# A change to a kernel

A Trainium2 kernel in raw Bass. Each change is traced through the code before it is run; then its result is given, and at the end why.

## The inputs

From the reference program:

~~~python
kernel_name = 'mk_hybrid_d2_jaxref_r8_63cb43'
~~~

The reference program's inputs, by name, type and shape:

~~~text
L0_attn_a_x: float32 [4, 256, 256]
L0_attn_a_Wq: float32 [256, 256]
L0_attn_a_bq: float32 [256]
L0_attn_a_Wk: float32 [256, 256]
L0_attn_a_bk: float32 [256]
L0_attn_a_Wv: float32 [256, 256]
L0_attn_a_bv: float32 [256]
L0_attn_a_Wo: float32 [256, 256]
L0_attn_a_bo: float32 [256]
L0_attn_b_Wq: float32 [256, 256]
L0_attn_b_bq: float32 [256]
L0_attn_b_Wk: float32 [16, 256]
L0_attn_b_bk: float32 [16]
L0_attn_b_Wv: float32 [16, 256]
L0_attn_b_bv: float32 [16]
L0_attn_b_Wo: float32 [256, 256]
L0_attn_b_bo: float32 [256]
L0_ffn_weight: float32 [256, 256]
L0_ffn_bias: float32 [256]
L0_ffn_ln_gamma: float32 [256]
L0_ffn_ln_beta: float32 [256]
L1_attn_a_Wq: float32 [256, 256]
L1_attn_a_Wkv: float32 [256, 64]
L1_attn_a_Wk: float32 [64, 256]
L1_attn_a_Wv: float32 [64, 256]
L1_attn_a_Wo: float32 [256, 256]
L1_attn_b_W_qkvz: float32 [256, 12288]
L1_attn_b_W_ba: float32 [256, 64]
L1_attn_b_conv_weight: float32 [8192, 4]
L1_attn_b_A_log: float32 [32]
L1_attn_b_dt_bias: float32 [32]
L1_attn_b_norm_weight: float32 [128]
L1_attn_b_W_out: float32 [4096, 256]
L1_ffn_gate_w: float32 [16, 256]
L1_ffn_w_gate: float32 [16, 256, 176]
L1_ffn_w_up: float32 [16, 256, 176]
L1_ffn_w_down: float32 [16, 176, 256]
L1_ffn_sw_gate: float32 [256, 352]
L1_ffn_sw_up: float32 [256, 352]
L1_ffn_sw_down: float32 [352, 256]
~~~

## The kernel

This version passes the check below. Parts that the changes do not touch are left out, as marked.

~~~python
from contextlib import ExitStack, contextmanager
import numpy as np
import concourse.bass as bass
from concourse import mybir
ALU = mybir.AluOpType
ACT = mybir.ActivationFunctionType
F32 = mybir.dt.float32
U32 = mybir.dt.uint32
I32 = mybir.dt.int32
AX = mybir.AxisListType.X
P = 128
SEQS, SEQ_LEN, DM = 4, 256, 256
TILES = SEQS * SEQ_LEN // P
HEADS, HD = 16, 16
EXPERTS, TOPK, CAP, INTER, SHARED = 16, 4, 128, 176, 352
CHUNK = 88
# ... lines 17 to 22 stand in the diff
        "ident": row == col,
        "incl": row <= col,
        "excl": row < col,
        "after": row > col,
        "ones": np.ones((P, P)),
        "block16": row // HD == col // HD,
        "head8": row // HD == np.arange(8)[None, :],
        "iota": np.broadcast_to(np.arange(EXPERTS), (P, EXPERTS)),
# ... lines 31 to 36 stand in the diff
        query = row + half * P
        seen = key[:, : (half + 1) * P]
        parts[f"strict{half}"] = np.where(seen < query, 0.0, NEG)
        window = (seen <= query) & ((query - seen < 128) | (seen < 16))
        parts[f"window{half}"] = np.where(window, 0.0, NEG)
    for level in range(FIRST_LEVEL, LEVELS):
        size = 1 << level
        pair = (row // (2 * size) == col // (2 * size)) & (row // size != col // size)
# ... lines 45 to 50 left out
    return np.concatenate([np.asarray(p, np.float32) for p in parts.values()], axis=1), at
# ... lines 52 to 67 left out
def stage(nc, *names):
    with ExitStack() as ctx:
        sems = [ctx.enter_context(nc.semaphore(n)) for n in names]
        with nc.Block() as block:
            yield (block, *sems)
        numbers = sorted(s.num for s in sems)
        start = 0
        for i, n in enumerate(numbers):
            if i + 1 == len(numbers) or numbers[i + 1] != n + 1:
                nc.sync.sem_clear(range(numbers[start], n + 1))
                start = i + 1
        nc.all_engine_barrier()
# ... lines 80 to 86 left out
class Chip:
    def __init__(self, nc, ctx, const_at, weight_at, row_at):
        def sb(name, shape):
            return ctx.enter_context(nc.sbuf_tensor(name, shape, F32))
        self.resid = sb("resid", [P, TILES, DM])
        self.normed = sb("normed", [P, TILES, DM])
        self.normed_t = sb("normed_t", [P, 2, TILES * P])
        self.ternary = sb("ternary", [P, 2, DM])
        self.consts = sb("consts", [P, max(b for _, b in const_at.values())])
        self.weights = sb("weights", [P, max(b for _, b in weight_at.values())])
        self.latent_up = sb("latent_up", [64, 2 * DM])
        self.rows = sb("rows", [1, max(b for _, b in row_at.values())])
# ... lines 99 to 109 stand in the diff
    def weight(self, name, halves=True):
        a, b = self.weight_at[name]
        w = self.weights[:, a:b]
        return w.rearrange("p (k n) -> p k n", k=2) if halves else w
    def row(self, name):
        a, b = self.row_at[name]
        return self.rows[0:1, a:b]
    def one_row(self):
        a, _ = self.const_at["ones"]
        return self.consts[0:1, a:a + P]
def spread(column, shape):
    return column.unsqueeze(column.ndim).to_broadcast(shape)
def rsqrt(dve, own, y, x, work):
    own(dve.tensor_scalar(work.bitcast(I32), x.bitcast(I32), 1, None, ALU.logical_shift_right))
    own(dve.tensor_scalar(y.bitcast(I32), work.bitcast(I32), -1.0, float(0x5F3759DF), ALU.mult, ALU.add))
    for _ in range(3):
# ... lines 126 to 157 stand in the diff
            return ctx.enter_context(nc.sbuf_tensor(f"tern_{name}_{c.part}", shape, F32))
        sums, scale, below = sb("abs_sums", [P, 1]), sb("tern_scale", [P, 1]), sb("below", [P, 2 * DM])
        w = c.weight("ffn_w", halves=False)
        flat = c.ternary[:, :, :].rearrange("p k n -> p (k n)")
        total = c.psum[:, 0, 0:1]
        with stage(nc, "own_dve", "sums_ready", "total_ready") as (block, own_dve, sums_ready, total_ready):
            @block.vector
            def _(dve):
                own = OwnResults(dve, own_dve)
                dve.wait_ge(c.background, c.background_total)
                dve.reduce_sum(sums[:, :], w, AX, apply_absolute_value=True).then_inc(sums_ready, 1)
                dve.wait_ge(total_ready, 1)
                own(dve.tensor_scalar(scale[:, :], total, 1.0 / (DM * DM), 1e-5, ALU.mult, ALU.add))
                own(dve.reciprocal(scale[:, :], scale[:, :]))
                own(dve.tensor_scalar(below[:, :], w, scale[:, 0:1], -0.5, ALU.mult, ALU.is_lt))
                own(dve.tensor_scalar(flat, w, scale[:, 0:1], 0.5, ALU.mult, ALU.is_gt))
                own(dve.tensor_tensor(flat, flat, below[:, :], ALU.subtract))
            @block.tensor
            def _(pe):
                pe.wait_ge(sums_ready, 1)
                pe.matmul(total, c.const("ones"), sums[:, :], start=True, stop=True).then_inc(total_ready, 1)
def normalise(nc, c, affine=False):
    with ExitStack() as ctx:
        def sb(name, shape):
            return ctx.enter_context(nc.sbuf_tensor(f"norm_{name}_{c.part}", shape, F32))
        stats, mean_var, rstd = sb("stats", [P, TILES, 6]), sb("mean_var", [P, TILES, 2]), sb("rstd", [P, TILES])
        var, work = sb("var_eps", [P, TILES]), sb("rsqrt_work", [P, TILES])
        with stage(nc, "own_dve", "tile_normed", "pair_turned", "all_copied") as (
                block, own_dve, tile_normed, pair_turned, all_copied):
# ... lines 187 to 207 left out
            def _(pe):
                for t in range(TILES):
                    pe.wait_ge(tile_normed, t + 1)
                    for k in range(2):
                        ins = pe.transpose(c.psum[:, 2 * (t // 4) + k, (t % 4) * P:(t % 4 + 1) * P],
                                           c.normed[:, t, k * P:(k + 1) * P], c.const("ident"))
                    ins.then_inc(pair_turned, 1)
            @block.scalar
            def _(act):
                for half in range(2):
                    act.wait_ge(pair_turned, 4 * half + 4)
                    for k in range(2):
                        dst = c.normed_t[:, k, half * 512:(half + 1) * 512]
                        src = c.psum[:, 2 * half + k, :]
                        if affine:
                            ins = act.activation(dst, src, ACT.Identity, scale=c.weight("gamma", False)[:, k:k + 1],
                                                 bias=c.weight("beta", False)[:, k:k + 1])
                        else:
                            ins = act.activation(dst, src, ACT.Copy)
                        ins.then_inc(all_copied, 1)
# ... lines 228 to 230 left out
        ins = pe.matmul(out, act_t[:, k, tile * P:(tile + 1) * P], w[:, k, :],
                        start=(k == 0), stop=(k == halves - 1 and bias is None))
    if bias is not None:
        ins = pe.matmul(out, one_row, bias, start=False, stop=True)
    return ins
def ternary_ffn(nc, c):
    with stage(nc, "tile_ready", "tile_added") as (block, tile_ready, tile_added):
        @block.tensor
        def _(pe):
            for t in range(TILES):
                token_major(pe, c.psum[:, t, 0:DM], c.normed_t, c.ternary, c.row("ffn_b"),
                            c.one_row(), t).then_inc(tile_ready, 1)
        @block.vector
        def _(dve):
            for t in range(TILES):
                dve.wait_ge(tile_ready, t + 1)
                dve.tensor_tensor(c.resid[:, t, :], c.psum[:, t, 0:DM], c.resid[:, t, :],
                                  ALU.add).then_inc(tile_added, 1)
def linear_attention(nc, c):
    with ExitStack() as ctx:
        def sb(name, shape):
            return ctx.enter_context(nc.sbuf_tensor(f"lin_{name}_{c.part}", shape, F32))
# ... lines 253 to 259 left out
        ps = c.psum
        with stage(nc, "own_dve", "q_ready", "k_ready", "v_ready", "q_copied", "k_copied", "v_copied",
# ... lines 262 to 332 left out
            def _(act):
                def copy_q(s):
# ... lines 335 to 337 left out
                    for half in range(2):
                        act.activation(q_t[:, s % 2, half, :], ps[:, 0, half * 256:(half + 1) * 256], ACT.Relu,
                                       bias=c.weight("a_bq", False)[:, half:half + 1]).then_inc(q_copied, 1)
                def copy_v(s):
# ... lines 342 to 344 left out
                    act.activation(v_one[:, s % 2, :, :, 0:128], ps[:, 2, :].rearrange("p (t h n) -> p t h n", t=2, h=2),
                                   ACT.Copy).then_inc(v_copied, 1)
                copy_q(0)
                act.wait_ge(own_dve, 1)
                copy_v(0)
                for s in range(SEQS):
# ... lines 351 to 355 left out
                    act.activation(out_t[:, :, :].rearrange("p h n -> p (h n)"), ps[:, 6, :],
                                   ACT.Copy).then_inc(turned_copied, 1)
# ... lines 358 to 360 left out
            def _(dve):
# ... lines 362 to 370 left out
                for s in range(SEQS):
# ... lines 372 to 404 left out
                    dve.tensor_tensor(c.resid[:, 2 * s:2 * s + 2, :], ps[:, 7, :].rearrange("p (t n) -> p t n", t=2),
                                      c.resid[:, 2 * s:2 * s + 2, :], ALU.add).then_inc(added, 1)
def softmax_attention(nc, c, kind):
# ... lines 408 to 410 left out
    DEPTH = 4
# ... lines 412 to 415 left out
    with ExitStack() as ctx:
        def sb(name, shape):
            return ctx.enter_context(nc.sbuf_tensor(f"soft_{name}_{c.part}", shape, F32))
# ... lines 419 to 423 left out
        top, shift, total, scale = (sb(n, [P, DEPTH, 8]) for n in ("top", "shift", "total", "scale"))
        out, out_t = sb("attn_out", [P, TILES, DM]), sb("attn_out_t", [P, 2, TILES * P])
        ps = c.psum
# ... lines 427 to 431 left out
        with stage(nc, "bank_ready", "act_copied", "dve_copied", "latent_ready", "latent_copied",
# ... lines 433 to 436 left out
            def _(pool):
                pool.wait_ge(act_copied, len(jobs))
                for g in range(2):
                    spread_keys(pool, g).then_inc(k_spread, 1)
# ... lines 441 to 474 left out
            def _(act):
                if latent:
                    for n in range(2):
                        act.wait_ge(latent_ready, n + 1)
                        act.activation(lat_t[:, n * 512:(n + 1) * 512], ps[0:64, 6 + n, :],
                                       ACT.Copy).then_inc(latent_copied, 1)
                for j, (dst, half, n) in enumerate(jobs):
                    act.wait_ge(bank_ready, j + 1)
                    to = (k_t if dst else q_t)[:, half, n * 512:(n + 1) * 512]
# ... lines 484 to 490 left out
            def _(dve):
                for t in range(0, TILES, 2):
                    dve.wait_ge(bank_ready, len(jobs) + t + 2)
                    dve.tensor_copy(v[:, t:t + 2, :], ps[:, 4 + (t // 2) % 2, :].rearrange("p (t n) -> p t n", t=2)
                                    ).then_inc(dve_copied, 1)
        with stage(nc, "own_dve", "own_act", "k_spread", "scores_ready", "masked_ready", "shift_ready",
# ... lines 497 to 500 left out
            def _(pool):
                for g in range(2, 2 * SEQS):
                    pool.wait_ge(scores_ready, 3 * (g - 1))
                    spread_keys(pool, g).then_inc(k_spread, 1)
# ... lines 505 to 545 left out
            def _(dve):
# ... lines 547 to 567 left out
                def scale_values(u):
# ... lines 569 to 573 left out
                    dve.tensor_tensor(out[:, 2 * s + tt, col:col + nh * HD].rearrange("p (h d) -> p h d", d=HD),
                                      ps[:, 6 + u % 2, 0:nh * HD].rearrange("p (h d) -> p h d", d=HD),
                                      spread(scale[:, u % DEPTH, 0:nh], [P, nh, HD]), ALU.mult).then_inc(values_scaled, 1)
# ... lines 577 to 584 left out
            def _(act):
                for u, (s, half, tt, h0, nh, nk) in enumerate(units):
                    act.wait_ge(shift_ready, u + 1)
                    if u >= 2:
                        act.wait_ge(probs_turned, u - 1)
                    if u >= DEPTH:
                        act.wait_ge(values_scaled, u - DEPTH + 1)
                    w = nk * P
                    for h in range(nh):
                        ins = act.activation(probs[:, u % 2, h * w:(h + 1) * w], masked[:, u % 2, h * w:(h + 1) * w],
                                             ACT.Exp, scale=0.25, bias=shift[:, u % DEPTH, h:h + 1],
                                             accum_out=total[:, u % DEPTH, h:h + 1])
                    ins.then_inc(probs_ready, 1)
        with stage(nc, "turned", "turned_copied", "proj_ready", "added") as (
                block, turned, turned_copied, proj_ready, added):
            @block.tensor
            def _(pe):
                for q in range(4):
                    half, n = divmod(q, 2)
                    for i in range(4):
                        t = 4 * n + i
                        ins = pe.transpose(ps[:, q, i * P:(i + 1) * P], out[:, t, half * P:(half + 1) * P],
                                           c.const("ident"))
                    ins.then_inc(turned, 1)
                pe.wait_ge(turned_copied, 4)
                for t in range(TILES):
                    token_major(pe, ps[:, 4 + t // 2, (t % 2) * DM:(t % 2 + 1) * DM], out_t, c.weight(kind + "_wo"),
                                None if latent else c.row("b_bo"), c.one_row(), t).then_inc(proj_ready, 1)
            @block.scalar
            def _(act):
                for q in range(4):
                    half, n = divmod(q, 2)
                    act.wait_ge(turned, q + 1)
                    act.activation(out_t[:, half, n * 512:(n + 1) * 512], ps[:, q, :], ACT.Copy).then_inc(turned_copied, 1)
            @block.vector
            def _(dve):
                for t in range(0, TILES, 2):
# ... lines 622 to 636 stand in the diff
            sp.dma_start(w_gu[:, e % DEEP, :, :], expert_gu[e].rearrange("(k p) n -> p k n", p=P)).then_inc(sem, 16)
            sp.dma_start(w_down[:, e % DEEP, :, :], expert_down[e].rearrange("(k p) n -> p k n", p=CHUNK)).then_inc(sem, 16)
        with ExitStack() as router:
            def rt(name, shape, dt=F32):
                return router.enter_context(nc.sbuf_tensor(f"moe_{name}_{c.part}", shape, dt))
            logits, stat = rt("logits", [P, TILES, EXPERTS]), rt("stat", [P, TILES])
            best, index = rt("best", [P, TILES, 8]), rt("index", [P, TILES, 8], U32)
# ... lines 644 to 651 stand in the diff
                        load_expert(sp, e, w_loaded)
                    sp.wait_ge(w_loaded, 32 * DEEP)
                @block.tensor
                def _(pe):
                    for t in range(TILES):
                        ins = token_major(pe, ps[:, 0, t * EXPERTS:(t + 1) * EXPERTS], c.normed_t,
                                          c.weight("gate_w"), None, None, t)
                    ins.then_inc(logits_ready, 1)
                    pe.wait_ge(picks_ready, 1)
                    flat = picks[:, :, :].rearrange("p t e -> p (t e)")
                    pe.matmul(ps[:, 1, 0:P], c.const("excl"), flat, start=True, stop=True)
                    pe.matmul(ps[:, 2, 0:P], c.const("ones"), flat, start=True, stop=True).then_inc(ranks_ready, 1)
                @block.scalar
# ... lines 665 to 670 stand in the diff
                    raw = ps[:, 0, 0:P].rearrange("p (t e) -> p t e", t=TILES)
                    full_shape = [P, TILES, EXPERTS]
                    dve.wait_ge(logits_ready, 1)
                    own(dve.reduce_max(stat[:, :], raw, AX))
                    dve.tensor_tensor(logits[:, :, :], raw, spread(stat[:, :], full_shape), ALU.subtract).then_inc(shifted, 1)
                    dve.wait_ge(exp_done, 1)
# ... lines 677 to 683 left out
                        ins = dve.max_index(index[:, t, :], best[:, t, :], logits[:, t, :])
                    own(ins)
                    own(dve.tensor_copy(index_f[:, :, :], index[:, :, :]))
                    own(dve.reduce_sum(stat[:, :], best[:, :, 0:TOPK], AX))
                    own(dve.tensor_scalar(stat[:, :], stat[:, :], 1e-20, None, ALU.add))
# ... lines 689 to 694 stand in the diff
                    own(dve.tensor_tensor(picks[:, :, :], picks[:, :, :], chosen[2][:, :, :], ALU.add))
                    dve.tensor_tensor(picks[:, :, :], picks[:, :, :], chosen[3][:, :, :], ALU.add).then_inc(picks_ready, 1)
                    own(dve.memset(before[:, 0, :], 0.0))
                    dve.wait_ge(ranks_ready, 1)
                    for t in range(1, TILES):
                        own(dve.tensor_tensor(before[:, t, :], ps[:, 2, (t - 1) * EXPERTS:t * EXPERTS],
                                              before[:, t - 1, :], ALU.add))
                    own(dve.tensor_tensor(before[:, :, :], ps[:, 1, 0:P].rearrange("p (t e) -> p t e", t=TILES),
                                          before[:, :, :], ALU.add))
                    for k in range(TOPK):
                        own(dve.tensor_tensor(held[:, :, :], chosen[k][:, :, :], before[:, :, :], ALU.mult))
                        own(dve.reduce_sum(rank[:, :], held[:, :, :], AX))
                        own(dve.tensor_scalar(full[:, :], rank[:, :], float(CAP), None, ALU.is_ge))
                        own(dve.scalar_tensor_tensor(out=spot[:, :], in0=index_f[:, :, k], scalar=float(CAP),
# ... lines 709 to 765 stand in the diff
                    pe.wait_ge(queue_loaded[e % RING], 16 * (e // RING + 1))
# ... lines 767 to 773 stand in the diff
                    e, w = j - TILES, width[j]
                    if j >= 2:
                        pe.wait_ge(mid_ready, j - 1)
                    if e >= 0:
                        pe.wait_ge(queue_copied, e + 1)
                        if e >= DEEP:
                            pe.wait_ge(w_loaded[e % DEEP], 32 * (e // DEEP))
# ... lines 781 to 795 left out
                def down(j):
# ... lines 797 to 800 left out
                    if e >= 2:
                        pe.wait_ge(out_copied, e - 1)
# ... lines 803 to 805 left out
                    ins.then_inc(down_ready, 1)
# ... lines 807 to 816 left out
            def _(act):
                for j in range(jobs + 3):
                    if TILES <= j + 1 < jobs:
                        e = j + 1 - TILES
                        act.wait_ge(queue_turned, e + 1)
                        if e >= 2:
                            act.wait_ge(gu_ready, TILES + e - 1)
                        act.activation(queue_t[:, e % 2, :, :].rearrange("p k n -> p (k n)"), ps[:, 7, 0:DM],
                                       ACT.Copy).then_inc(queue_copied, 1)
                    if j < jobs:
# ... lines 827 to 830 left out
                        act.activation(tanh[:, j % 2, 0:w], ps[:, 2 * (j % 2), 0:w], ACT.Tanh,
                                       scale=0.5).then_inc(tanh_ready, 1)
                    if 1 <= j <= jobs:
                        m = j - 1
                        act.wait_ge(mid_turned, m + 1)
                        if m >= 2:
                            act.wait_ge(down_ready, m - 1)
                        n = width[m] // CHUNK
                        act.activation(mid_t[:, m % 2, 0:n, :].rearrange("p i n -> p (i n)"), ps[0:CHUNK, 4, 0:n * P],
                                       ACT.Copy).then_inc(mid_copied, 1)
                    e = j - 3 - TILES
                    if e >= 0:
# ... lines 843 to 853 stand in the diff
                for j in range(jobs + 2):
                    if j < jobs:
                        w = width[j]
                        dve.wait_ge(tanh_ready, j + 1)
                        if j >= 2:
                            dve.wait_ge(mid_turned, j - 1)
                        own(dve.scalar_tensor_tensor(out=tanh[:, j % 2, 0:w], in0=tanh[:, j % 2, 0:w], scalar=1.0,
                                                     in1=ps[:, 2 * (j % 2), 0:w], op0=ALU.add, op1=ALU.mult))
                        dve.tensor_tensor(mid[:, j % 2, 0:w], ps[:, 2 * (j % 2) + 1, 0:w], tanh[:, j % 2, 0:w],
                                          ALU.mult).then_inc(mid_ready, 1)
                    if 2 <= j < TILES + 2:
                        t = j - 2
# ... lines 866 to 881 stand in the diff
        def sb(name, shape):
            return ctx.enter_context(nc.sbuf_tensor(f"gates_{name}_{c.part}", shape, F32))
        wide = [P, TILES, V_HEADS]
        beta, neg, u, s, s2, q, sp, g = (sb(n, wide) for n in ("g_beta", "g_neg", "g_u", "g_s", "g_s2", "g_q", "g_sp", "g_g"))
        upto, behind, rate = sb("g_upto", wide), sb("g_behind", wide), sb("g_rate", [P, V_HEADS])
        ps = c.psum
# ... lines 888 to 890 left out
        with stage(nc, "own_dve", "raw_ready", "args_ready", "exps_ready", "g_ready", "sums_ready", "sums_exp") as (
                block, own_dve, raw_ready, args_ready, exps_ready, g_ready, sums_ready, sums_exp):
            @block.tensor
            def _(pe):
                for t in range(TILES):
                    token_major(pe, ps[:, 0, t * 64:(t + 1) * 64], c.normed_t, c.weight("w_ba"), c.row("dt_bias"),
                                c.one_row(), t)
                pe.matmul(ps[:, 1, 0:V_HEADS], c.one_row(), c.row("a_log"), start=True, stop=True).then_inc(raw_ready, 1)
                pe.wait_ge(g_ready, 1)
                pe.matmul(ps[:, 2, 0:256], c.const("incl"), flat(g), start=True, stop=True)
                pe.matmul(ps[:, 3, 0:256], c.const("after"), flat(g), start=True, stop=True).then_inc(sums_ready, 1)
            @block.scalar
            def _(act):
                act.wait_ge(args_ready, 2)
                act.activation(beta[:, :, :], beta[:, :, :], ACT.Exp).then_inc(exps_ready, 1)
                act.activation(u[:, :, :], neg[:, :, :], ACT.Exp).then_inc(exps_ready, 1)
                act.activation(rate[:, :], ps[:, 1, 0:V_HEADS], ACT.Exp).then_inc(exps_ready, 1)
                act.wait_ge(sums_ready, 1)
                act.activation(flat(upto), ps[:, 2, 0:256], ACT.Exp).then_inc(sums_exp, 1)
                act.activation(flat(behind), ps[:, 3, 0:256], ACT.Exp).then_inc(sums_exp, 1)
# ... lines 911 to 940 left out
def gated_delta(nc, c, qkvz, conv, w_out, block_rows):
    BETA, G, UPTO, BEHIND = range(4)
    Q, K = 0, 1
    ident, incl, after = c.const("ident"), c.const("incl"), c.const("after")
    a, _ = c.const_at["incl"]
    causal = c.consts[:, a:a + 2 * P]
    ps = c.psum
# ... lines 948 to 966 left out
    with ExitStack() as ctx:
        def sb(name, shape):
            return ctx.enter_context(nc.sbuf_tensor(f"gd_{name}_{c.part}", shape, F32))
# ... lines 970 to 1010 left out
            def _(sp):
                load_qkv(sp, 0, first_loaded)
                load_taps(sp, 0, first_loaded)
                load_z(sp, 0, first_loaded)
                sp.wait_ge(first_loaded, 48)
            @block.vector
            def _(dve):
                dve.memset(raw[:, :, :, 0:TAPS - 1], 0.0).then_inc(cleared, 1)
                dve.memset(solved[:, :, :], 0.0).then_inc(cleared, 1)
                dve.memset(m[:, :, :, :], 0.0).then_inc(cleared, 1)
                dve.wait_ge(cleared, 3)
                diagonal = solved[:, :, :].rearrange("p c j -> p (c j)")[:, 0:BLOCK * BLOCK:BLOCK + 1]
                dve.memset(diagonal, 1.0).then_inc(cleared, 1)
        def step(head, front, back, tail):
            following = head + 1
            with stage(nc, "own_dve", "w_loaded", "wo_loaded", "gate_copied", "proj_ready", "raw_copied", "z_ready",
# ... lines 1027 to 1046 left out
                def _(sp):
                    if back:
                        for b in range(P // BLOCK):
                            rows = slice(b * BLOCK, (b + 1) * BLOCK)
                            sp.dma_start(block_rows[0, rows, :, :].rearrange("c j i -> j c i"),
                                         a_t[rows, :, :, rows].rearrange("j v t i -> j (v t) i")).then_inc(blocks_out, 16)
# ... lines 1053 to 1060 left out
                        for b in range(P // BLOCK):
                            rows = slice(b * BLOCK, (b + 1) * BLOCK)
# ... lines 1063 to 1082 left out
                    if n:
                        sp.wait_ge(w_loaded, 16 * n)
# ... lines 1085 to 1261 left out
                def _(act):
# ... lines 1263 to 1268 left out
                    def half_tanh(b):
# ... lines 1270 to 1272 left out
                        act.activation(fm[:, b, :], mixed[:, b % 2, :, :].rearrange("p s n -> p (s n)"), ACT.Tanh,
                                       scale=0.5).then_inc(conv_tanh_done, 1)
# ... lines 1275 to 1280 left out
                    def copy_m(level, g):
# ... lines 1282 to 1285 left out
                        act.activation(half_blocks(m[:, v, 4 * half:4 * half + 4, :], level, 0),
                                       half_blocks(four(g % 2), level, 0), ACT.Copy, scale=-1.0).then_inc(m_copied, 1)
# ... lines 1288 to 1297 left out
                    def copy_core(v):
# ... lines 1299 to 1301 left out
                        act.activation(core_t[:, v, :].rearrange("p (t n) -> p t n", n=P), two(2 * v), ACT.Copy,
                                       scale=c.weight("norm_w", False)[:, 0:1]).then_inc(core_copied, 1)
# ... lines 1304 to 1308 left out
                    if back:
                        for b in range(2):
                            act.activation(fm_back[:, b, :].rearrange("p (s n) -> p s n", n=P), each(fm[:, b, :].rearrange(
                                "p (t n) -> p t n", n=P), 1), ACT.Copy).then_inc(fm_handed, 1)
# ... lines 1313 to 1340 left out
                    if front:
                        act.wait_ge(k_turned, 1)
                        act.activation(k_tm[:, :, :], two(6), ACT.Copy).then_inc(k_copied, 1)
# ... lines 1344 to 1357 left out
                    if back:
                        for v in range(2):
                            act.wait_ge(state_ready, v + 1)
                            act.activation(state[:, v, :, :], four(2 + v), ACT.Copy).then_inc(state_copied, 1)
# ... lines 1362 to 1365 left out
                            act.activation(each(core[:, v, :, :], 0), four(v), ACT.Copy).then_inc(o0_copied, 1)
# ... lines 1367 to 1395 left out
                def _(dve):
                    own = OwnResults(dve, own_dve)
                    def solve_blocks():
                        dve.wait_ge(blocks_in, 16)
                        for i in range(1, BLOCK):
                            row = blocks[:, 0:i, i].unsqueeze(1).to_broadcast([P, i, i])
# ... lines 1402 to 1409 left out
                    def tap(b, n):
                        to = mixed[:, b % 2, :, :]
# ... lines 1412 to 1423 left out
                    def silu(b):
                        dve.wait_ge(conv_tanh_done, b + 1)
                        dve.scalar_tensor_tensor(out=fm[:, b, :], in0=fm[:, b, :], scalar=1.0,
                                                 in1=mixed[:, b % 2, :, :].rearrange("p s n -> p (s n)"),
                                                 op0=ALU.add, op1=ALU.mult).then_inc(fm_ready, 1)
                    def z_silu_of(q):
                        dve.wait_ge(z_tanh, q + 1)
                        zq = z_silu[:, 2 * q:2 * q + 2, :].rearrange("p t n -> p (t n)")
                        dve.scalar_tensor_tensor(out=zq, in0=zq, scalar=1.0, in1=ps[:, 4 + q, :],
                                                 op0=ALU.add, op1=ALU.mult).then_inc(z_done, 1)
                    def norm_columns():
                        dve.wait_ge(norms_ready, 4)
                        dve.tensor_scalar(flat2(norm2), ps[:, 4, 0:2 * TILES], 4e-6, None, ALU.add).then_inc(scalars_ready, 1)
# ... lines 1437 to 1453 left out
                    def mask_gram(i):
                        q = gram_order[i]
                        dve.wait_ge(gram_ready, i + 1)
                        dve.tensor_tensor(gram[:, 2 * q:2 * q + 2, :, :].rearrange("p t b n -> p t (b n)"),
                                          ps[:, 4 + q, :].rearrange("p (t n) -> p t n", t=2),
                                          causal.unsqueeze(1).to_broadcast([P, 2, 2 * P]), ALU.mult).then_inc(gram_masked, 1)
# ... lines 1460 to 1487 left out
                    if front:
                        dve.tensor_copy(gate[:, :, :, :].rearrange("p k t v -> p (k t v)"),
                                        all_gates[:, bass.ds(following * 64, 64)]).then_inc(gate_copied, 1)
# ... lines 1491 to 1498 left out
                    if tail:
                        for q in range(4):
                            dve.wait_ge(proj_out, q + 1)
                            to = c.resid[:, 2 * q:2 * q + 2, :].rearrange("p t n -> p (t n)")
                            dve.tensor_tensor(to, ps[:, q, :], to, ALU.add).then_inc(added, 1)
# ... lines 1504 to 1565 left out
                    if back:
                        for v in range(2):
                            dve.wait_ge(o1_ready, v + 1)
                            dve.tensor_tensor(each(core[:, v, :, :], 1), four(v), q_state[:, v, :, :],
                                              ALU.add).then_inc(core_ready, 1)
# ... lines 1571 to 1576 left out
def store_result(nc, c, out):
    with stage(nc, "stored") as (block, stored):
        @block.sync
        def _(sp):
            for s in range(SEQS):
                sp.dma_start(out[s].rearrange("(t p) d -> p t d", p=P),
                             c.resid[:, 2 * s:2 * s + 2, :]).then_inc(stored, 16)
            sp.wait_ge(stored, 16 * SEQS)
def build(nc, x, consts, const_at, weights, latent_up, rows, shared_down, expert_gu, expert_down,
# ... lines 1586 to 1607 stand in the diff
        for part in parts[first:upto]:
            c.part += 1
            part()
        store_result(nc, c, out)
def lay(w):
    return w.reshape(2, P, -1).transpose(1, 0, 2).reshape(P, -1)
def arrange(inputs):
    a = {k: np.asarray(v) for k, v in inputs.items()}
# ... lines 1616 to 1632 left out
    rows = {
        "a_bk": a["L0_attn_a_bk"], "a_bv": a["L0_attn_a_bv"], "a_bo": a["L0_attn_a_bo"], "ffn_b": a["L0_ffn_bias"],
        "b_bv": np.tile(a["L0_attn_b_bv"], HEADS), "b_bo": a["L0_attn_b_bo"],
# ... lines 1636 to 1639 left out
    consts, _ = constant_table()
# ... lines 1641 to 1661 left out
    _, const_at = constant_table()
# ... lines 1663 to 1672 left out
~~~

## The check

Each version is built for the chip and then run in the instruction-level simulator with its race detector on. The run must end, and the outputs must be finite and agree with the reference within bounds. A version can fail by a data race, a semaphore race, a deadlock, NaN or inf, wrong values, a read of memory that it has not written, or a refusal by the build. The simulator fills memory that was never written with NaN and refuses most reads of bytes that still belong to an earlier tile.

## Change 1, to the kernel above

~~~diff
--- before.py
+++ after.py
@@ -17,6 +17,8 @@
 K_HEADS, V_HEADS, DK, TAPS = 16, 32, 128, 4
 BLOCK, FIRST_LEVEL, LEVELS = 16, 4, 7
 NEG = -1e30
+def as_bits(whole):
+    return whole.astype(np.uint32).view(np.float32)
 def constant_table():
     row, col = np.arange(P)[:, None], np.arange(P)[None, :]
     parts = {
@@ -31,6 +33,8 @@
         "decay": np.exp(-((np.arange(2)[None, :] * P + row) / SEQ_LEN).astype(np.float32)),
         "row_valid": (np.arange(2)[None, :] * P + row) > 0,
         "row_all": np.ones((P, 2)),
+        "token": as_bits(np.arange(TILES)[None, :] * P + row),
+        "empty_slot": np.concatenate([np.zeros((P, DM)), as_bits(TILES * P + row), np.zeros((P, 1))], axis=1),
     }
     key = np.arange(SEQ_LEN)[None, :]
     for half in range(2):
@@ -99,11 +103,11 @@
         self.shared_down = sb("shared_down", [CHUNK, 4, DM])
         self.psum = ctx.enter_context(nc.psum_tensor("banks", [P, 8, 512], F32))
         self.const_at, self.weight_at, self.row_at = const_at, weight_at, row_at
-        self.zeros = sb("zeros", [P, DM])
         self.background = ctx.enter_context(nc.semaphore("background"))
+        self.filled = ctx.enter_context(nc.semaphore("filled"))
         self.part = 0
         self.software_dma = [(ctx.enter_context(nc.semaphore(f"scattered{i}")),
-                              [ctx.enter_context(nc.semaphore(f"gathered{i}_{b}")) for b in range(8)]) for i in range(2)]
+                              [ctx.enter_context(nc.semaphore(f"summed{i}_{b}")) for b in range(2)]) for i in range(2)]
     def const(self, name):
         a, b = self.const_at[name]
         return self.consts[:, a:b]
@@ -126,32 +130,35 @@
         own(dve.tensor_tensor(work, y, y, ALU.mult))
         own(dve.scalar_tensor_tensor(out=work, in0=work, scalar=-0.5, in1=x, op0=ALU.mult, op1=ALU.mult))
         own(dve.scalar_tensor_tensor(out=y, in0=work, scalar=1.5, in1=y, op0=ALU.add, op1=ALU.mult))
-def load_everything(nc, c, x, const_in, weight_in, latent_in, row_in, down_in, zero_rows):
+def load_everything(nc, c, x, const_in, weight_in, latent_in, row_in, down_in, queues, sums):
     early = c.weight_at["ffn_w"][0]
     late = c.weight_at["a_bq"][0]
-    with stage(nc, "loaded", "zero_ready") as (block, loaded, zero_ready):
+    with stage(nc, "loaded", "consts_loaded") as (block, loaded, consts_loaded):
         @block.sync
         def _(sp):
             for q in range(4):
                 sp.dma_start(c.resid[:, 2 * q:2 * q + 2, :],
                              x[q].rearrange("(t p) d -> p t d", p=P)).then_inc(loaded, 16)
-            sp.dma_start(c.consts[:, :], const_in).then_inc(loaded, 16)
+            sp.dma_start(c.consts[:, :], const_in).then_inc(consts_loaded, 16)
             sp.dma_start(c.rows[:, :], row_in).then_inc(loaded, 16)
             sp.dma_start(c.weights[:, late:], weight_in[:, late:]).then_inc(loaded, 16)
             sp.dma_start(c.weights[:, 0:early], weight_in[:, 0:early]).then_inc(loaded, 16)
             for to, src in ((c.weights[:, early:late], weight_in[:, early:late]), (c.latent_up[:, :], latent_in),
                             (c.shared_down[:, :, :], down_in)):
                 sp.dma_start(to, src).then_inc(c.background, 16)
-            sp.wait_ge(zero_ready, 1)
-            for rows in zero_rows:
+            sp.wait_ge(consts_loaded, 16)
+            empty = c.const("empty_slot")
+            for rows in queues:
                 n = rows.shape[0] // P
                 sp.dma_start(rows.rearrange("(a p) d -> p a d", p=P),
-                             c.zeros[:, :].unsqueeze(1).to_broadcast([P, n, DM])).then_inc(c.background, 16)
-            sp.wait_ge(loaded, 8 * 16)
-        @block.vector
-        def _(dve):
-            dve.memset(c.zeros[:, :], 0.0).then_inc(zero_ready, 1)
-    c.background_total = 16 * (3 + len(zero_rows))
+                             empty.unsqueeze(1).to_broadcast([P, n, DM + 2])).then_inc(c.filled, 16)
+            for rows in sums:
+                n = rows.shape[0] // P
+                sp.dma_start(rows.rearrange("(a p) d -> p a d", p=P),
+                             empty[:, 0:DM].unsqueeze(1).to_broadcast([P, n, DM])).then_inc(c.filled, 16)
+            sp.wait_ge(loaded, 7 * 16)
+    c.background_total = 16 * 3
+    c.filled_total = 16 * (len(queues) + len(sums))
 def ternary_weights(nc, c):
     with ExitStack() as ctx:
         def sb(name, shape):
@@ -622,15 +629,16 @@
                     dve.wait_ge(proj_ready, t + 2)
                     dve.tensor_tensor(c.resid[:, t:t + 2, :], ps[:, 4 + t // 2, :].rearrange("p (t n) -> p t n", t=2),
                                       c.resid[:, t:t + 2, :], ALU.add).then_inc(added, 1)
-def mixture_of_experts(nc, c, expert_gu, expert_down, queue_rows, expert_rows):
-    zero_row = EXPERTS * CAP
+def mixture_of_experts(nc, c, expert_gu, expert_down, queue_rows, token_sums):
     DEEP, RING = 8, 4
+    ID, SHARE = DM, DM + 1
     with ExitStack() as ctx:
         def sb(name, shape, dt=F32):
             return ctx.enter_context(nc.sbuf_tensor(f"moe_{name}_{c.part}", shape, dt))
         weight = sb("choice_weight", [P, TILES, 8])
         chosen = [sb(f"chosen{k}", [P, TILES, EXPERTS]) for k in range(TOPK)]
-        to_row, from_row = sb("to_row", [P, TOPK, TILES], U32), sb("from_row", [P, TOPK, TILES], U32)
+        to_row = sb("to_row", [P, TOPK, TILES], U32)
+        sent = sb("sent", [P, TOPK, TILES, DM + 2])
         ps = c.psum
         w_gu, w_down = sb("w_gu", [P, DEEP, 2, 2 * INTER]), sb("w_down", [CHUNK, DEEP, 2, DM])
         def load_expert(sp, e, sem):
@@ -644,8 +652,8 @@
             index_f = rt("index_f", [P, TILES, 8])
             picks, before = rt("picks", [P, TILES, EXPERTS]), rt("before", [P, TILES, EXPERTS])
             rank, held, full, spot = rt("rank", [P, TILES]), rt("held", [P, TILES, EXPERTS]), rt("full", [P, TILES]), rt("spot", [P, TILES])
-            with stage(nc, "own_dve", "logits_ready", "shifted", "exp_done", "picks_ready", "ranks_ready", "w_loaded") as (
-                    block, own_dve, logits_ready, shifted, exp_done, picks_ready, ranks_ready, w_loaded):
+            with stage(nc, "own_dve", "logits_ready", "shifted", "exp_done", "picks_ready", "ranks_ready", "w_loaded", "rows_copied") as (
+                    block, own_dve, logits_ready, shifted, exp_done, picks_ready, ranks_ready, w_loaded, rows_copied):
                 @block.sync
                 def _(sp):
                     for e in range(DEEP):
@@ -665,6 +673,8 @@
                 def _(act):
                     act.wait_ge(shifted, 1)
                     act.activation(logits[:, :, :], logits[:, :, :], ACT.Exp).then_inc(exp_done, 1)
+                    for k in range(TOPK):
+                        act.activation(sent[:, k, :, 0:DM], c.normed[:, :, :], ACT.Copy).then_inc(rows_copied, 1)
                 @block.vector
                 def _(dve):
                     own = OwnResults(dve, own_dve)
@@ -689,6 +699,9 @@
                     own(dve.reciprocal(stat[:, :], stat[:, :]))
                     own(dve.tensor_tensor(weight[:, :, :], best[:, :, :], spread(stat[:, :], [P, TILES, 8]), ALU.mult))
                     for k in range(TOPK):
+                        own(dve.tensor_scalar(sent[:, k, :, SHARE], weight[:, :, k], 0.5, None, ALU.mult))
+                        own(dve.tensor_copy(sent[:, k, :, ID].bitcast(U32), c.const("token").bitcast(U32)))
+                    for k in range(TOPK):
                         own(dve.tensor_tensor(chosen[k][:, :, :], c.const("iota").unsqueeze(1).to_broadcast(full_shape),
                                               spread(index_f[:, :, k], full_shape), ALU.is_equal))
                     own(dve.tensor_tensor(picks[:, :, :], chosen[0][:, :, :], chosen[1][:, :, :], ALU.add))
@@ -709,57 +722,51 @@
                                                      in1=rank[:, :], op0=ALU.mult, op1=ALU.add))
                         own(dve.scalar_tensor_tensor(out=to_row[:, k, :], in0=full[:, :], scalar=65536.0,
                                                      in1=spot[:, :], op0=ALU.mult, op1=ALU.add))
-                        own(dve.tensor_scalar(rank[:, :], spot[:, :], -1.0, float(zero_row), ALU.mult, ALU.add))
-                        own(dve.tensor_tensor(rank[:, :], rank[:, :], full[:, :], ALU.mult))
-                        own(dve.tensor_tensor(from_row[:, k, :], rank[:, :], spot[:, :], ALU.add))
         jobs = TILES + EXPERTS
-        queue, queue_t = sb("queue", [P, RING, DM]), sb("queue_t", [P, 2, 2, P])
+        queue, queue_t = sb("queue", [P, EXPERTS, DM + 2]), sb("queue_t", [P, 2, 2, P])
         tanh, mid, mid_t = sb("tanh", [P, 2, SHARED]), sb("mid", [P, 2, SHARED]), sb("mid_t", [CHUNK, 2, 4, P])
         expert_out = sb("expert_out", [P, RING, DM])
-        gathered = sb("gathered", [P, 8, DM])
+        summed = sb("summed", [P, SEQS, 2, 2, DM])
         width = [SHARED if j < TILES else INTER for j in range(jobs)]
-        scattered, gathers = c.software_dma.pop()
+        scattered, sums_done = c.software_dma.pop()
         with stage(nc, "own_dve", "queue_turned", "queue_copied", "gu_ready", "tanh_ready", "mid_ready",
                    "mid_turned", "mid_copied", "down_ready", "down_read", "out_copied", "combined",
-                   *[f"queue_loaded{b}" for b in range(RING)], *[f"out_stored{b}" for b in range(RING)],
+                   *[f"queue_loaded{b}" for b in range(RING)], *[f"sums_back{s}" for s in range(SEQS)],
                    *[f"w_loaded{b}" for b in range(DEEP)]) as (
                 block, own_dve, queue_turned, queue_copied, gu_ready, tanh_ready, mid_ready,
                 mid_turned, mid_copied, down_ready, down_read, out_copied, combined, *per_buffer):
-            queue_loaded, out_stored, w_loaded = per_buffer[:RING], per_buffer[RING:2 * RING], per_buffer[2 * RING:]
+            queue_loaded, sums_back, w_loaded = per_buffer[:RING], per_buffer[RING:RING + SEQS], per_buffer[RING + SEQS:]
             @block.gpsimd
             def _(pool):
+                pool.wait_ge(c.filled, c.filled_total)
                 for t in range(TILES):
                     for k in range(TOPK):
                         pool.indirect_dma_start(
                             out=queue_rows, out_offset=bass.IndirectOffsetOnAxis(ap=to_row[:, k, t:t + 1], axis=0),
-                            in_=c.normed[:, t, :], in_offset=None, bounds_check=EXPERTS * CAP - 1,
+                            in_=sent[:, k, t, :], in_offset=None, bounds_check=EXPERTS * CAP - 1,
                             oob_is_err=False).then_inc(scattered, 16)
-                for b in range(RING):
-                    pool.wait_ge(out_stored[b], 16 * EXPERTS // RING)
-                for g in range(TILES * TOPK):
-                    t, k = divmod(g, TOPK)
-                    if g >= 8:
-                        pool.wait_ge(combined, g - 7)
+                for e in range(EXPERTS):
+                    pool.wait_ge(out_copied, e + 1)
+                    if e >= 2:
+                        pool.wait_ge(sums_done[e % 2], 16 * (e // 2))
                     pool.indirect_dma_start(
-                        out=gathered[:, g % 8, :], out_offset=None, in_=expert_rows,
-                        in_offset=bass.IndirectOffsetOnAxis(ap=from_row[:, k, t:t + 1], axis=0)
-                    ).then_inc(gathers[g % 8], 16)
+                        out=token_sums[e % 2],
+                        out_offset=bass.IndirectOffsetOnAxis(ap=queue[:, e, ID:ID + 1].bitcast(U32), axis=0),
+                        in_=expert_out[:, e % RING, :], in_offset=None, compute_op=ALU.add).then_inc(sums_done[e % 2], 16)
             @block.sync
             def _(sp):
-                def load_queue(e):
-                    if e >= RING:
-                        sp.wait_ge(queue_turned, e - RING + 1)
-                    sp.dma_start(queue[:, e % RING, :], queue_rows[e * CAP:(e + 1) * CAP, :]
-                                 ).then_inc(queue_loaded[e % RING], 16)
                 sp.wait_ge(scattered, 16 * TILES * TOPK)
-                for e in range(RING):
-                    load_queue(e)
                 for e in range(EXPERTS):
-                    if e + RING < EXPERTS:
-                        load_queue(e + RING)
-                    if 2 <= e < EXPERTS - DEEP + 2:
-                        sp.wait_ge(down_ready, TILES + e - 1)
-                        load_expert(sp, e - 2 + DEEP, w_loaded[(e - 2) % DEEP])
+                    sp.dma_start(queue[:, e, :], queue_rows[e * CAP:(e + 1) * CAP, :]).then_inc(queue_loaded[e % RING], 16)
+                for e in range(2, EXPERTS - DEEP + 2):
+                    sp.wait_ge(down_ready, TILES + e - 1)
+                    load_expert(sp, e - 2 + DEEP, w_loaded[(e - 2) % DEEP])
+                for b in range(2):
+                    sp.wait_ge(sums_done[b], 16 * EXPERTS // 2)
+                for s in range(SEQS):
+                    for b in range(2):
+                        sp.dma_start(summed[:, s, b, :, :], token_sums[b][s * SEQ_LEN:(s + 1) * SEQ_LEN, :].rearrange(
+                            "(t p) d -> p t d", p=P)).then_inc(sums_back[s], 16)
             @block.tensor
             def _(pe):
                 def turn_queue(e):
@@ -767,7 +774,7 @@
                     if e:
                         pe.wait_ge(queue_copied, e)
                     for kk in range(2):
-                        ins = pe.transpose(ps[:, 7, kk * P:(kk + 1) * P], queue[:, e % RING, kk * P:(kk + 1) * P],
+                        ins = pe.transpose(ps[:, 7, kk * P:(kk + 1) * P], queue[:, e, kk * P:(kk + 1) * P],
                                            c.const("ident"))
                     ins.then_inc(queue_turned, 1)
                 def gate_and_up(j):
@@ -843,11 +850,9 @@
                         b = e % RING
                         act.wait_ge(down_ready, TILES + e + 1)
                         if e >= RING:
-                            act.wait_ge(out_stored[b], 16 * (e // RING))
+                            act.wait_ge(sums_done[e % 2], 16 * ((e - RING) // 2 + 1))
                         act.activation(expert_out[:, b, :], ps[:, 5 + (TILES + e) % 2, 0:DM], ACT.Copy,
-                                       scale=0.5).then_inc(out_copied, 1)
-                        act.wait_ge(out_copied, e + 1)
-                        act.dma_start(expert_rows[e * CAP:(e + 1) * CAP, :], expert_out[:, b, :]).then_inc(out_stored[b], 16)
+                                       scale=queue[:, e, SHARE:SHARE + 1]).then_inc(out_copied, 1)
             @block.vector
             def _(dve):
                 own = OwnResults(dve, own_dve)
@@ -866,16 +871,13 @@
                         dve.wait_ge(down_ready, t + 1)
                         dve.scalar_tensor_tensor(out=c.resid[:, t, :], in0=ps[:, 5 + t % 2, 0:DM], scalar=0.5,
                                                  in1=c.resid[:, t, :], op0=ALU.mult, op1=ALU.add).then_inc(down_read, 1)
-                for g in range(TILES * TOPK):
-                    t, k = divmod(g, TOPK)
-                    dve.wait_ge(gathers[g % 8], 16 * (g // 8 + 1))
-                    if g:
-                        dve.wait_ge(combined, g)
-                    else:
+                for seq in range(SEQS):
+                    dve.wait_ge(sums_back[seq], 32)
+                    if not seq:
                         dve.wait_ge(down_read, TILES)
-                    dve.scalar_tensor_tensor(out=c.resid[:, t, :], in0=gathered[:, g % 8, :],
-                                             scalar=weight[:, t, k:k + 1], in1=c.resid[:, t, :],
-                                             op0=ALU.mult, op1=ALU.add).then_inc(combined, 1)
+                    to = c.resid[:, 2 * seq:2 * seq + 2, :]
+                    own(dve.tensor_tensor(to, summed[:, seq, 0, :, :], to, ALU.add))
+                    dve.tensor_tensor(to, summed[:, seq, 1, :, :], to, ALU.add).then_inc(combined, 1)
 def gates_of_all_heads(nc, c, gates):
     BETA, G, UPTO, BEHIND = range(4)
     with ExitStack() as ctx:
@@ -1586,22 +1588,22 @@
           qkvz, conv, w_out, out, upto=99, first=0):
     weight_at, _ = offsets(WEIGHT_WIDTHS)
     row_at, _ = offsets(ROW_WIDTHS)
-    queues = [nc.dram_tensor(f"queue_rows{i}", [EXPERTS * CAP, DM], F32).ap() for i in range(2)]
-    outs = [nc.dram_tensor(f"expert_rows{i}", [(EXPERTS + 1) * CAP, DM], F32).ap() for i in range(2)]
+    queues = [nc.dram_tensor(f"queue_rows{i}", [EXPERTS * CAP, DM + 2], F32).ap() for i in range(2)]
+    sums = [[nc.dram_tensor(f"token_sums{i}_{b}", [(TILES + 1) * P, DM], F32).ap() for b in range(2)] for i in range(2)]
     block_rows = nc.dram_tensor("block_rows", [3, P, BLOCK, BLOCK], F32).ap()
     with ExitStack() as ctx:
         c = Chip(nc, ctx, const_at, weight_at, row_at)
         load_everything(nc, c, x, consts, weights, latent_up, rows, shared_down,
-                        queues + [o[EXPERTS * CAP:, :] for o in outs])
+                        queues, sums[0] + sums[1])
         parts = [
             lambda: (normalise(nc, c), linear_attention(nc, c), ternary_weights(nc, c)),
             lambda: (normalise(nc, c, True), ternary_ffn(nc, c)),
             lambda: (normalise(nc, c), softmax_attention(nc, c, "b")),
             lambda: (normalise(nc, c, True), ternary_ffn(nc, c)),
             lambda: (normalise(nc, c), softmax_attention(nc, c, "c")),
-            lambda: (normalise(nc, c), mixture_of_experts(nc, c, expert_gu, expert_down, queues[0], outs[0])),
+            lambda: (normalise(nc, c), mixture_of_experts(nc, c, expert_gu, expert_down, queues[0], sums[0])),
             lambda: (normalise(nc, c), gated_delta(nc, c, qkvz, conv, w_out, block_rows)),
-            lambda: (normalise(nc, c), mixture_of_experts(nc, c, expert_gu, expert_down, queues[1], outs[1])),
+            lambda: (normalise(nc, c), mixture_of_experts(nc, c, expert_gu, expert_down, queues[1], sums[1])),
         ]
         if first:
             ternary_weights(nc, c)
~~~

### Trace

1. The diff, hunk by hunk.
- `as_bits` is added; it views uint32 bits as float32.
- `constant_table` gains `token` [128, 8] and `empty_slot` [128, 258].
- `Chip` drops `zeros`, adds semaphore `filled`, and replaces 8 `gathered` semaphores per MoE part by 2 `summed` ones.
- `load_everything` moves the consts load to `consts_loaded`; the fills of 2 queues and 4 sum tensors count on `c.filled`.
- The MoE prologue drops `from_row` and adds `sent` [P, 4, 8, 258].
- The router adds `rows_copied`, four ACT copies into `sent`, and DVE writes of columns SHARE and ID.
- `queue` grows from 4 ring slots to 16 expert slots; `summed` replaces `gathered`; `sums_back` replaces `out_stored`.
- Pool scatters `sent`, then scatter-adds expert outputs into `token_sums`.
- SP issues every queue load, then the expert weights, then reads the sums back.
- PE reads `queue[:, e]`. ACT scales by SHARE and waits on `sums_done`. DVE adds two partial sums per sequence.
- `build` makes the `queue_rows` tensors 258 wide and adds the sum tensors.

2. Constants. `np.concatenate([np.zeros(...), as_bits(...), ...])` promotes to float64 and `np.asarray(p, np.float32)` goes back. Do the bits survive? The value 1024 becomes 1024·2^-149, which float64 holds exactly, and the cast back gives the same subnormal. `causal` takes columns a to a+256 from `incl`, and `excl` still follows it directly. Closed.

3. Startup counts. `loaded` gets 4 (x) + rows + two weight loads = 7 increments of 16, and `sp.wait_ge(loaded, 7 * 16)` matches. `c.background` gets 3. `c.filled` gets 2 + 4 = 6 fills, 96, and `filled_total` is 16·(2+4) = 96. Each fill is issued after `sp.wait_ge(consts_loaded, 16)`, with one DMA on that semaphore. Queue fill: 2048/128 = 16 blocks of 258; sums: 1152/128 = 9 blocks of 256. Pool waits for 96 before its first scatter. Closed.

4. Space. The MoE part's own tensors, in bytes per partition: weight 256, chosen 2048, to_row 128, sent 33024, w_gu 22528, w_down 16384, queue 16512, queue_t 2048, tanh 2816, mid 2816, mid_t 4096, expert_out 4096, summed 16384: 123136. The persistent `weights` and `rows` widths are in left-out lines, so the total cannot be formed. About 208 KiB is usable, leaving about 89,700 bytes for persistent tensors. resid, normed, normed_t, ternary, latent_up and shared_down take 32768. Some risk remains; nothing printed shows an overflow.

5. `sent`. ACT writes columns 0:256 while DVE writes 257 and 256, so the bytes are disjoint. `tensor_copy` of U32 to U32 carries values up to 1023 exactly. `weight` was written under `own(...)` before its column is halved. `rows_copied` has no waiter; the reader, Pool's scatter, is in the next stage, behind the end of the `nc.Block` and `nc.all_engine_barrier()`. Whether the block end waits for ACT's completion is the builder's matter; no printed line shows a gap. Row width 258 matches `queue_rows`.

6. Scatter. 32 DMAs each add 16; SP waits for 16·8·4 = 512, the whole total, so partial counts cannot deceive it. Destinations are unique (expert, rank) rows, and over-full choices exceed `bounds_check`. Closed.

7. Queue loads. The new lines are
`for e in range(EXPERTS): sp.dma_start(queue[:, e, :], ...).then_inc(queue_loaded[e % RING], 16)`, with nothing between the DMAs. The removed `load_queue` held `if e >= RING: sp.wait_ge(queue_turned, e - RING + 1)`. That wait protected the ring slot; did it do anything else? PE's wait is unchanged: `pe.wait_ge(queue_loaded[e % RING], 16 * (e // RING + 1))`.
First trip, e = 0: PE waits `queue_loaded[0] >= 16`. SP has issued e = 0, 4, 8 and 12, and all four count on `queue_loaded[0]`.
Middle trip, e = 4: PE waits for 32 while 8 and 12 can also be in flight. Last trip on this semaphore, e = 12: 64, the full total, is sound.
Before the change, load 4 was issued only after `queue_turned >= 1`, so PE had already passed its wait for 16, and one DMA at a time was in flight per semaphore.

8. Can SP's issue order save it? The DMAs share one queue, but the Trainium skill's DMA page says completion is not FIFO per issuing engine. A DMA runs over up to 16 engines, each adding 1 as its own share lands. It also states that two DMAs in flight sharing a semaphore let the later one's early completions fill the count for the earlier. With e = 0, 12 increments from load 0 plus 4 from load 4 make 16 while shares of `queue[:, 0, :]` are missing. Distinct destinations per expert remove the overwrite, but they do not identify the increments. No other wait on the path to PE's transpose, such as `queue_copied`, covers the load. The fault is real: the wait for 16 can be met by different increments.

9. Dependents. ACT's `scale=queue[:, e, SHARE:SHARE + 1]` and Pool's offset `queue[:, e, ID:ID + 1]` rely on the same PE wait, through `down_ready` and `out_copied`. They inherit the weakness and add no separate order.

10. Scatter-add. Does `sums_done` have the same trouble? Pool waits `sums_done[e % 2] >= 16 * (e // 2)` before issuing e: e = 2 waits 16, e = 3 waits 16 on the other, e = 14 waits 112. One accumulate is in flight per semaphore and per tensor, which also keeps the read-modify-writes apart. Within one DMA a token occurs at most once per expert, and empty slot p names row 1024+p, so indices are unique. ACT at e = 4 waits `sums_done[0] >= 16` (expert 0) and at e = 5 `sums_done[1] >= 16` (expert 1), the previous users of slots 0 and 1. Accumulation from GpSimd is legal. Closed.

11. Tail. SP waits for 128 on both, eight adds each. Each `sums_back[s]` gets two DMAs and DVE waits 32, the total. `down_read >= TILES` precedes the first add into `resid`, and `own` separates the two adds of a sequence. SP issues weight loads for e = 2..9, waiting on `down_ready` up to 16; experts 8..15 obtain weights before their wait, and no cycle appears.

12. Weighing. The only fault established is the shared `queue_loaded[b]` with four unordered loads, present from the first expert of the first MoE part. It shows first as a wait that other increments can meet, before any stale read it may cause. The space sum is a lesser, open risk. The forecast is a semaphore race on the `queue_loaded` waits.

Verdict before the run: it fails with a semaphore race (chance of passing: 10 in 100).

### Result

The version failed with a semaphore race.

~~~text
SemaphoreRace: PE (I-4865) waits for semaphore $218 queue_loaded0 >= 16, which can be met by SP (I-4716) (incremented it to 16) and also by SP (I-4720) (incremented it to 32): on hardware the wait may pass after either.
~~~

## Trying a fix

Steps 7 and 8 found it: `queue_loaded0` ($218), PE I-4865's wait for 16, and SP I-4716 and I-4720, four apart like loads 0 and 4. A repair must make PE's count unambiguous; waiting for the full 64 keeps every load issued up front and adds no semaphore.

~~~diff
--- before.py
+++ after.py
@@ -771,5 +771,5 @@
             def _(pe):
                 def turn_queue(e):
-                    pe.wait_ge(queue_loaded[e % RING], 16 * (e // RING + 1))
+                    pe.wait_ge(queue_loaded[e % RING], 16 * EXPERTS // RING)
                     if e:
                         pe.wait_ge(queue_copied, e)
~~~

Each `queue_loaded[b]` receives four loads, 64 in all, so no other increments can meet PE's wait and all four rows have landed. SP issues the 16 loads after `scattered` alone, before any wait on PE, so no cycle arises. ACT's and Pool's reads of `queue` stay behind this wait. Space and semaphore counts are unchanged. The remaining risk is a fault in the scatter-add or the numerics that the stop at I-4865 hid; `sums_done` and `sums_back` counts appear sound. Chance of passing: 85 in 100.

The patched version passed the check.

The run confirms that waiting for 64 ends the `queue_loaded` race, and the whole version passes the check; it was not run on a chip. The patch cures the fault, with more order than needed: the transpose for expert 0 also waits for loads 4, 8 and 12, so its overlap with those loads is given up. All sixteen loads are still issued back to back.

## Why change 1 failed

The rule is in the Trainium skill's DMA page: DMAs in flight together must not share a semaphore when a wait asks for fewer increments than all of them make. Before the change, `sp.wait_ge(queue_turned, e - RING + 1)` put each later load's increments after the PE's earlier wait. By that page a chip could transpose partly stale queue rows; not run.

The trace in hindsight. Steps 7 and 8 decided it, and both hold. Step 4 left the total open because widths are not printed, and step 5 left the end of the block to the builder; the patched version has the same tensors and stages, so the build and the check accept both. It also keeps the scatter-add and its `sums_done` waits, which passed in the simulator; nothing about the chip follows from that.

To carry over. When a ring becomes one slot per item and the slot-reuse wait is dropped, check whether that wait also kept a single DMA in flight per semaphore, and whether every increment that a wait on the shared count leaves out is still ordered after that wait or after the increments that it counts.
